# A change to a kernel

A Trainium2 kernel in raw Bass. Each change is traced through the code before it is run; then its result is given, and at the end why.

## The inputs

From the reference program:

~~~python
kernel_name = 'mk_seq_preln_d1_jaxref_r8_88c9b0'
~~~

The reference program's inputs, by name, type and shape:

~~~text
L0_attn_x: float32 [2, 512, 256]
L0_attn_W_qkv: float32 [6144, 256]
L0_attn_conv_w: float32 [6144, 4]
L0_attn_W_ab: float32 [32, 256]
L0_attn_b_ab: float32 [32]
L0_attn_W_g: float32 [2048, 256]
L0_attn_W_o: float32 [256, 2048]
L0_ffn_Wr: float32 [256, 12]
L0_ffn_br: float32 [12]
L0_ffn_w1: float32 [12, 256, 640]
L0_ffn_b1: float32 [12, 640]
L0_ffn_w2: float32 [12, 640, 256]
L0_ffn_b2: float32 [12, 256]
L0_ffn_Wp1: float32 [256, 128]
L0_ffn_bp1: float32 [128]
L0_ffn_Wp2: float32 [128, 1]
L0_ffn_bp2: float32 [1]
~~~

## The kernel

This version passes the check below. Parts that the changes do not touch are left out, as marked.

~~~python
from contextlib import ExitStack
import numpy as np
import concourse.bass as bass
# ... lines 4 to 9 stand in the diff
P = 128
B, SEQ, D = 2, 512, 256
TOK = B * SEQ
NT = TOK // P
NC = SEQ // P
KD = D // P
HEADS = 16
TAPS = 4
HG = 2
GROUPS = HEADS // HG
M = HG * NT
BLK = 32
NB = P // BLK
E, TOPK, I = 12, 3, 640
KI = I // P
LN_EPS = 1e-5
NORM_EPS2 = 1e-24
STREAMS = HG * B
# ... lines 28 to 33 left out
def block_kernel(nc, x, wqkvg, convw, wab, bab, wo, wr, br, w1, b1, w2, b2, wp1, bp1, wp2, bp2, out):
    with ExitStack() as ctx:
        def sb(name, shape, dt=F32):
            return ctx.enter_context(nc.sbuf_tensor(name, shape, dt))
        def sem(name):
            return ctx.enter_context(nc.semaphore(name))
        bank = [ctx.enter_context(nc.psum_tensor(f"bank{i}", [P, 512], F32)) for i in range(8)]
        decay_dram = nc.dram_tensor("decay_rows", [HEADS, TOK], F32).ap()
        chunk_decay_dram = nc.dram_tensor("chunk_decay_rows", [HEADS, NT], F32).ap()
        lower_dram = nc.dram_tensor("lower_blocks", [NB, M, BLK, BLK], F32).ap()
        invT_dram = nc.dram_tensor("inverse_blocks_t", [NB, M, BLK, BLK], F32).ap()
        inv_dram = nc.dram_tensor("inverse_blocks", [NB, M, BLK, BLK], F32).ap()
        resid = sb("resid", [P, NT, D])
        normedT = sb("normedT", [P, KD, TOK])
        ident = sb("ident", [P, P])
        ones = sb("ones", [P, P])
        stats = sb("stats", [P, NT, 6])
# ... lines 51 to 130 stand in the diff
            step(s)
# ... lines 132 to 138 stand in the diff
                                            ALU.subtract, ALU.mult)
            return s
        def wait_alone(eng, what, value):
            value = eng.to_reg(value)
            eng.wait_ge(consts, 9)
            eng.wait_ge(what, value)
        w_in = [sem("w_in_head0"), sem("w_in_head1")]
        decay_in = [sem("decay_in_b0"), sem("decay_in_b1")]
# ... lines 147 to 163 left out
        inverted = sem("inverted")
        inverse_t = sem("inverse_t")
        inv_out, inv_in = sem("inv_out"), sem("inv_in")
        merge_mm = sem("merge_mm")
        merge_v, merge_s = sem("merge_v"), sem("merge_s")
        ks_done, rhs_done, y_done, y_copied = sem("ks_done"), sem("rhs_done"), sem("y_done"), sem("y_copied")
        gain_done, inner_done, inner_scaled = sem("gain_done"), sem("inner_done"), sem("inner_scaled")
        o_done, state_done = sem("o_done"), sem("state_done")
# ... lines 172 to 181 stand in the diff
        ab_ready, ab_z, ab_exp, ab_sig = sem("ab_ready"), sem("ab_z"), sem("ab_exp"), sem("ab_sig")
        rows_ready, rows_sb, decay_cols, chunk_in = sem("rows_ready"), sem("rows_sb"), sem("decay_cols"), sem("chunk_in")
        dram_rows, decay_sb = sem("dram_rows"), sem("decay_sb")
        step1 = sem("step1")
        with nc.Block() as block:
            @block.sync
            def _(sp):
                sp.dma_start(resid[:, :, :], x.rearrange("(n p) d -> p n d", p=P)).then_inc(in_x, 16)
                sp.dma_start(wab_sb[:, :, :], wab).then_inc(in_small, 16)
                sp.dma_start(bab_sb[:, :], bab.partition_broadcast(P)).then_inc(in_small, 16)
# ... lines 192 to 195 left out
                sp.dma_start(chunk_decay[:, :, :], chunk_decay_dram.partition_broadcast(P)).then_inc(chunk_in, 16)
                sp.wait_ge(chunk_in, 16)
            @block.gpsimd
            def _(pool):
# ... lines 200 to 202 left out
                nc.gpsimd.memset(half[:, :], 0.5).then_inc(consts, 1)
                nc.gpsimd.memset(conv_far[:, :, :], 0.0).then_inc(consts, 1)
                nc.gpsimd.memset(invT[:, :, :], 0.0).then_inc(consts, 1)
                nc.gpsimd.memset(inv_low[:, :, :], 0.0).then_inc(consts, 1)
# ... lines 207 to 212 left out
            @block.vector
            def _(dve):
                count = [0]
                def step(ins):
                    count[0] += 1
                    ins.then_inc(step1, 1)
                    dve.wait_ge(step1, count[0])
# ... lines 220 to 226 stand in the diff
                dve.wait_ge(ab_ready, 1)
                dve.wait_ge(in_small, 32)
                nc.vector.tensor_tensor(alpha_beta[:, :, :], bank[4][:, 0:NT * 32].rearrange("p (n h) -> p n h", n=NT),
                                        bab_sb[:, :].unsqueeze(1).to_broadcast([P, NT, 32]), ALU.add).then_inc(ab_z, 1)
                dve.wait_ge(ab_exp, 1)
                step(nc.vector.tensor_scalar(alpha_beta[:, :, :], alpha_beta[:, :, :], 1.0, None, ALU.add))
                nc.vector.reciprocal(alpha_beta[:, :, :], alpha_beta[:, :, :]).then_inc(ab_sig, 1)
                dve.wait_ge(rows_ready, 1)
                for k in range(2):
                    s = nc.vector.tensor_copy(alpha_rows[:, k * 512:(k + 1) * 512], bank[5 + k][0:HEADS, :])
# ... lines 237 to 244 left out
                nc.vector.tensor_tensor_scan(decay_rows, reset_rows, impulse_rows, 0.0, ALU.mult, ALU.add).then_inc(rows_sb, 1)
# ... lines 246 to 253 left out
            def _(act):
                act.wait_ge(consts, 9)
                act.wait_ge(var_ready, 1)
                nc.scalar.activation(rstd[:, :].unsqueeze(2), mean_var[:, :, 1:2], ACT.Sqrt, bias=eps_col[:, :]).then_inc(std_ready, 1)
                act.wait_ge(ab_z, 1)
                nc.scalar.activation(alpha_beta[:, :, :], alpha_beta[:, :, :], ACT.Exp, scale=-1.0).then_inc(ab_exp, 1)
            @block.tensor
            def _(pe):
                pe.wait_ge(consts, 9)
                pe.wait_ge(normed_ready, 1)
                for k in range(KD):
                    for n in range(NT):
                        b_no = 2 * k + n // 4
# ... lines 267 to 290 left out
        def until(eng, what, per, g, k, alone=False):
            if isinstance(g, int) and g * per + k <= 0:
                return
            (wait_alone if alone else type(eng).wait_ge)(eng, what, g * per + (k + 1))
        def tokens(b, c=None):
            return slice(b * SEQ, (b + 1) * SEQ) if c is None else slice(b * SEQ + c * P, b * SEQ + (c + 1) * P)
# ... lines 297 to 302 left out
        with nc.Block() as block:
            @block.sync
            def _(sp):
                def load_w(g, hh):
                    sp.dma_start(w_sb[:, hh, :, :, :], wqkvg[bass.ds(g * HG + hh, 1)].squeeze(0)).then_inc(w_in[hh], 16)
                    sp.dma_start(cw_sb[:, hh, :, :], convw[bass.ds(g * HG + hh, 1)].squeeze(0)).then_inc(w_in[hh], 16)
# ... lines 309 to 311 left out
                def during_front(g, last, sub_g, back_g):
# ... lines 313 to 328 left out
                    sp.wait_ge(blocks_out, g * (16 * NB) + 16 * NB)
# ... lines 330 to 344 left out
                def load_wo(g, par):
                    until(sp, wo_added, 4, g, 0)
                    sp.dma_start(wo_sb[:, par, :, :], wo[bass.ds(g * HG, HG)].rearrange("h e d -> e h d")).then_inc(wo_in, 16)
# ... lines 348 to 365 left out
            def _(pe):
# ... lines 367 to 458 left out
                def back(g, par):
# ... lines 460 to 464 left out
                    for i in range(SLOTS + 3):
# ... lines 466 to 471 left out
                        if 1 <= i <= SLOTS:
# ... lines 473 to 484 left out
                            nc.tensor.matmul(bank[j % 3][:, 0:P], invT[:, m, :], rhs, start=True, stop=True).then_inc(y_done, 1)
# ... lines 486 to 510 left out
                    for n in range(NT):
# ... lines 512 to 514 left out
                        if n % 2:
                            s.then_inc(wo_done, 1)
# ... lines 517 to 530 left out
            def _(act):
                def turn_inverse(g):
                    until(act, inverted, 1, g, 1)
                    nc.scalar.copy(sub_in, sub_inv.rearrange("p a b -> p b a")).then_inc(inverse_t, 1)
                def front(g, par, sub_g):
                    def outer_taps(u):
# ... lines 537 to 545 left out
                        nc.scalar.activation(conv[:, u % 2, :], bank[typ][:, :], ACT.Copy,
                                             scale=cw_sb[:, hh, typ, 3:4]).then_inc(far_done, 1)
                        until(act, near_done, 3 * PAIRS, g, max(u - 1, 0))
                        nc.scalar.activation(conv_far[:, u % 2, 3:512], bank[typ][:, 0:509], ACT.Copy,
                                             scale=cw_sb[:, hh, typ, 0:1]).then_inc(far_done, 1)
                    def silu(u):
# ... lines 552 to 556 left out
                        dst = (qT[:, par, hh, tokens(b)], kT[:, par, hh, tokens(b)], vT[:, p % 2, :])[typ]
                        nc.scalar.activation(dst, conv[:, u % 2, :], ACT.Silu).then_inc(silu_done, 1)
                        if typ == 2:
                            until(act, proj_done, 4 * PAIRS, g, 4 * p + 4)
                            nc.scalar.activation(gated[:, par, hh, tokens(b)], bank[3][:, :], ACT.Silu).then_inc(silu_done, 1)
# ... lines 562 to 578 left out
                def merge(g):
                    until(act, merge_mm, 8, g, 2)
                    nc.scalar.mul(cross[96:128, :, 0:32], blocks_of(bank[2][96:128, :], 32), -1.0).then_inc(merge_s, 1)
                    until(act, merge_mm, 8, g, 3)
                    nc.scalar.copy(inv64[32:64, :, 0:32], blocks_of(bank[6][32:64, :], 32)).then_inc(merge_s, 1)
                    until(act, merge_mm, 8, g, 6)
                    nc.scalar.mul(cross[64:128, 8:16, :], blocks_of(bank[5][64:128, :], 64), -1.0).then_inc(merge_s, 1)
                    until(act, merge_mm, 8, g, 8)
                    nc.scalar.copy(invT[0:64, 8:16, 64:128], blocks_of(bank[0][0:64, :], 64)).then_inc(merge_s, 1)
                def back(g, par):
                    def inner(i):
# ... lines 590 to 592 left out
                        nc.scalar.activation(o_sb[:, i % 2, :], bank[3 + i % 2][:, 0:P], ACT.Copy,
                                             scale=qk_scales[:, par, hh, b * NC + c, 1:2]).then_inc(inner_scaled, 1)
                    for i in range(SLOTS + 1):
                        if i < SLOTS:
                            until(act, y_done, SLOTS, g, i + 1)
                            until(act, inner_done, SLOTS, g, max(i - 1, 0))
                            nc.scalar.copy(y_sb[:, i % 2, :], bank[i % 3][:, 0:P]).then_inc(y_copied, 1)
# ... lines 600 to 615 left out
            def _(pool):
                def front(g, par):
                    def add_outer(u):
                        until(pool, far_done, 6 * PAIRS, g, 2 * u + 2)
                        nc.gpsimd.tensor_tensor(conv[:, u % 2, :], conv[:, u % 2, :], conv_far[:, u % 2, :],
                                                ALU.add).then_inc(near_done, 1)
                    def square(p):
                        hh, b = divmod(p, B)
                        for qk, src in enumerate((qT, kT)):
# ... lines 625 to 627 left out
                            nc.gpsimd.tensor_tensor(squares[:, qk, :], s, s, ALU.mult).then_inc(squared, 1)
                    def roots(p):
                        until(pool, sums_read, PAIRS, g, p + 1)
                        until(pool, post_v, PAIRS, g, p)
                        nc.gpsimd.tensor_tensor(norms[:, 1, :], norms[:, 0, :], half[:, :], ALU.pow).then_inc(rooted, 1)
                    def impulse(p):
# ... lines 634 to 636 left out
                        nc.gpsimd.tensor_tensor(decayed[:, :, :], ident[:, :].unsqueeze(1).to_broadcast([P, NC, P]),
                                                qk_scales[:, par, hh, b * NC:(b + 1) * NC, 3:4].to_broadcast([P, NC, P]),
                                                ALU.mult).then_inc(impulses, 1)
# ... lines 640 to 655 left out
                    nc.gpsimd.memset(sub_inv.rearrange("p a b -> p (a b)")[:, 0:BLK * BLK:BLK + 1], 1.0).then_inc(cleared, 1)
# ... lines 657 to 662 left out
            def _(dve):
                def substitute(g, k):
                    s, part = divmod(k, 2)
# ... lines 666 to 678 left out
                    ins.then_inc(*((sub_step, 1) if k < SUB_STEPS - 1 else (inverted, 1)))
                def front(g, par, sub_g):
                    count = [0]
                    def step(ins):
                        count[0] += 1
                        ins.then_inc(front_step, 1)
                        until(dve, front_step, FRONT_STEPS, g, count[0])
                    def inner_taps(u):
# ... lines 687 to 692 left out
                        nc.vector.scalar_tensor_tensor(conv[:, u % 2, 2:512], bank[typ][:, 0:510],
                                                       cw_sb[:, hh, typ, 1:2], conv[:, u % 2, 2:512],
                                                       ALU.mult, ALU.add).then_inc(conv_done, 1)
                    def scales(p):
# ... lines 697 to 699 left out
                        nc.vector.tensor_scalar(norms[:, 0, :], bank[4][:, 0:8], NORM_EPS2, None, ALU.max).then_inc(sums_read, 1)
                        until(dve, sums_read, PAIRS, g, p + 1)
                        step(nc.vector.reciprocal(sc[:, :, 3:4], norms[:, 0, NC:2 * NC].unsqueeze(2)))
                        nc.vector.tensor_tensor(sc[:, :, 3:4], sc[:, :, 3:4],
                                                alpha_beta[:, b * NC:(b + 1) * NC, bass.ds(g * HG + (HEADS + hh), 1)],
                                                ALU.mult).then_inc(scaled, 1)
# ... lines 706 to 712 left out
                    def chunk_mats(p):
                        hh, b = divmod(p, B)
                        until(dve, impulses, PAIRS, g, p + 1)
                        dve.wait_ge(decay_in[b], g * (16 * HG) + 16 * (hh + 1))
                        step(nc.vector.tensor_tensor_scan(decayed[:, :, :].rearrange("p c t -> p (c t)"), decay_bc[:, b, :],
                                                          decayed[:, :, :].rearrange("p c t -> p (c t)"), 0.0, ALU.mult, ALU.add))
                        for c2 in range(2):
                            until(dve, products, 2 * PAIRS, g, 2 * p + c2 + 1)
                            m = hh * NT + b * NC + 2 * c2
                            nc.vector.tensor_tensor(masks[:, par, m:m + 2, :, :],
                                                    bank[6 + c2][:, :].rearrange("p (c a t) -> p c a t", c=2, a=2),
                                                    decayed[:, 2 * c2:2 * c2 + 2, :].unsqueeze(2).to_broadcast([P, 2, 2, P]),
                                                    ALU.mult).then_inc(post_m, 1)
                        until(dve, turned_k, PAIRS, g, p + 1)
                        nc.vector.tensor_tensor(vk[:, par, 1, hh, b * NC:(b + 1) * NC, :],
                                                bank[4][:, :].rearrange("p (c e) -> p c e", c=NC),
                                                decayed[:, :, P - 1:P].to_broadcast([P, NC, P]), ALU.mult).then_inc(post_k, 1)
# ... lines 730 to 751 left out
                def merge(g):
                    until(dve, merge_mm, 8, g, 1)
                    nc.vector.tensor_scalar(cross[32:64, :, 0:32], blocks_of(bank[0][32:64, :], 32), -1.0, None, ALU.mult).then_inc(merge_v, 1)
                    until(dve, merge_mm, 8, g, 3)
                    nc.vector.tensor_copy(invT[0:32, :, 32:64], blocks_of(bank[4][0:32, :], 32)).then_inc(merge_v, 1)
                    until(dve, merge_mm, 8, g, 4)
                    nc.vector.tensor_copy(invT[64:96, :, 96:128], blocks_of(bank[1][64:96, :], 32)).then_inc(merge_v, 1)
                    until(dve, merge_mm, 8, g, 5)
                    nc.vector.tensor_scalar(cross[64:128, 0:8, :], blocks_of(bank[3][64:128, :], 64), -1.0, None, ALU.mult).then_inc(merge_v, 1)
                    until(dve, merge_mm, 8, g, 7)
                    nc.vector.tensor_copy(invT[0:64, 0:8, 64:128], blocks_of(bank[7][0:64, :], 64)).then_inc(merge_v, 1)
                def back(g, par, sub_g):
                    def right_side(i):
# ... lines 765 to 768 left out
                        nc.vector.scalar_tensor_tensor(rhs_sb[:, i % 2, :], bank[i % 3][:, 0:P],
                                                       neg_decay[:, n, bass.ds(g * HG + hh, 1)], vk[:, par, 0, hh, n, :],
                                                       ALU.mult, ALU.add).then_inc(rhs_done, 1)
                    def gain(i):
                        c, s_no, hh, b, m = slot(i)
                        until(dve, gain_done, KS_SLOTS, g, i + 1)
                        if c == 0:
                            nc.vector.tensor_copy(state[:, s_no, :], bank[5][:, 0:P]).then_inc(state_done, 1)
                        else:
                            nc.vector.scalar_tensor_tensor(state[:, s_no, :], state[:, s_no, :],
                                                           chunk_decay[:, bass.ds(g * HG + hh, 1), b * NC + c], bank[5][:, 0:P],
                                                           ALU.mult, ALU.add).then_inc(state_done, 1)
                    def outputs(i):
                        c, s_no, hh, b, m = slot(i)
                        until(dve, inner_scaled, SLOTS, g, i + 1)
                        nc.vector.scalar_tensor_tensor(o_sb[:, i % 2, :], bank[3 + i % 2][:, P:2 * P],
                                                       qk_scales[:, par, hh, b * NC + c, 2:3], o_sb[:, i % 2, :],
                                                       ALU.mult, ALU.add).then_inc(o_done, 1)
                    def gate(c):
                        until(dve, o_turned, SLOTS, g, 4 * c + 4)
                        v = gated[:, par, :, :].rearrange("p h (b t) -> p h b t", b=B)[:, :, :, c * P:(c + 1) * P]
                        nc.vector.tensor_tensor(v, v, bank[6 + c % 2][:, :].rearrange("p (h b t) -> p h b t", h=HG, b=B),
                                                ALU.mult).then_inc(o_gated, 1)
# ... lines 792 to 803 left out
                    for q in range(4):
# ... lines 805 to 808 left out
                        nc.vector.tensor_tensor(resid[:, 2 * q:2 * q + 2, :], resid[:, 2 * q:2 * q + 2, :],
                                                bank[q][:, :].rearrange("p (n d) -> p n d", n=2), ALU.add).then_inc(wo_added, 1)
# ... lines 811 to 813 left out
                with dve.Fori(0, GROUPS // 2 - 1) as it:
                    for half_no in range(2):
                        g = it * 2 + half_no
                        front(g + 1, 1 - half_no, g)
                        merge(g)
                        back(g, half_no, g + 1)
                front(LAST, 1, LAST - 1)
                merge(LAST - 1)
                back(LAST - 1, 0, LAST)
                for k in range(SUB_STEPS - SUB_FRONT, SUB_STEPS):
# ... lines 824 to 884 stand in the diff
                pe.wait_ge(turned_sb3, 4)
                pe.wait_ge(e_small, 128)
                for n in range(NT):
                    for k in range(KD):
# ... lines 889 to 894 stand in the diff
                for n in range(NT):
                    s = nc.tensor.transpose(bank[6 + n // 4][0:E, (n % 4) * P:(n % 4 + 1) * P], token_w[:, n, :], ident[:, :])
# ... lines 897 to 925 stand in the diff
                            s = nc.tensor.matmul(bank[0][:, k * B + b:k * B + b + 1], acc[:, b * NC + c, k * P:(k + 1) * P], ones[:, 0:1],
                                                 start=c == 0, stop=c == NC - 1)
                s.then_inc(pool_mm, 1)
                pe.wait_ge(pool_sb, 1)
                for k in range(KD):
                    s = nc.tensor.matmul(bank[1][:, 0:B], wp1_sb[:, k, :], pooled[:, k * B:(k + 1) * B], start=k == 0, stop=k == KD - 1)
                s.then_inc(hid_mm, 1)
                pe.wait_ge(hid_sb, 1)
                nc.tensor.matmul(bank[2][:, 0:B], wp2_bc, hidden, start=True, stop=True).then_inc(phi_mm, 1)
# ... lines 935 to 950 stand in the diff
                step(nc.vector.tensor_tensor(logits, bank[4][:, 0:NT * E].rearrange("p (n e) -> p n e", n=NT),
                                             br_sb.unsqueeze(1).to_broadcast([P, NT, E]), ALU.add))
                step(nc.vector.tensor_reduce(row_max, logits, AX.X, ALU.max))
                nc.vector.tensor_tensor(logits, logits, row_max.unsqueeze(2).to_broadcast([P, NT, E]), ALU.subtract).then_inc(shifted, 1)
                dve.wait_ge(exped, 1)
                step(nc.vector.tensor_reduce(row_sum, probs, AX.X, ALU.add))
                step(nc.vector.reciprocal(row_inv, row_sum))
                step(nc.vector.tensor_tensor(probs, probs, row_inv.unsqueeze(2).to_broadcast([P, NT, E]), ALU.mult))
                for n in range(NT):
                    s = nc.vector.max(top8[:, n, :], probs[:, n, :])
                step(s)
                for n in range(NT):
                    s = nc.vector.max_index(top_idx[:, n, :], top8[:, n, :], probs[:, n, :])
                step(s)
                nc.vector.tensor_copy(top_no, top_idx[:, :, :])
                nc.vector.tensor_tensor(top_w, top8[:, :, 0:TOPK], top8[:, :, 0:1].to_broadcast([P, NT, TOPK]), ALU.subtract).then_inc(top_shift, 1)
                dve.wait_ge(top_exp, 1)
                step(nc.vector.tensor_reduce(top_sum, top_w, AX.X, ALU.add))
                step(nc.vector.reciprocal(top_sum, top_sum))
                step(nc.vector.tensor_tensor(top_w, top_w, top_sum.unsqueeze(2).to_broadcast([P, NT, TOPK]), ALU.mult))
                dve.wait_ge(expert_no_ready, 1)
                for k in range(TOPK):
                    one = pick_one if k else picked[:, :, 0:E]
                    step(nc.vector.tensor_tensor(one, expert_no.unsqueeze(1).to_broadcast([P, NT, E]),
                                                 top_no[:, :, k:k + 1].to_broadcast([P, NT, E]), ALU.is_equal))
                    if k:
                        step(nc.vector.tensor_tensor(picked[:, :, 0:E], picked[:, :, 0:E], pick_one, ALU.add))
                        step(nc.vector.tensor_tensor(pick_one, pick_one, top_w[:, :, k:k + 1].to_broadcast([P, NT, E]), ALU.mult))
                        step(nc.vector.tensor_tensor(picked[:, :, E:2 * E], picked[:, :, E:2 * E], pick_one, ALU.add))
# ... lines 980 to 985 stand in the diff
                step(nc.vector.tensor_tensor(expert_w[:, E:2 * E], bank[5][:, E:2 * E], expert_w[:, 0:E], ALU.mult))
                nc.vector.tensor_tensor(token_w, picked[:, :, 0:E], expert_w[:, E:2 * E].unsqueeze(1).to_broadcast([P, NT, E]),
                                        ALU.mult).then_inc(weights_ready, 1)
                dve.wait_ge(wT_ready, 1)
                for k in range(2):
                    s = nc.vector.tensor_copy(token_wT[0:E, k * 512:(k + 1) * 512], bank[6 + k][0:E, :])
# ... lines 992 to 1008 stand in the diff
                nc.vector.tensor_scalar(hidden, bank[1][:, 0:B], bp1_sb, 0.0, ALU.add, ALU.max).then_inc(hid_sb, 1)
                dve.wait_ge(phi_mm, 1)
                nc.vector.tensor_scalar(phi, bank[2][:, 0:B], bp2_sb, None, ALU.add).then_inc(phi_z, 1)
                dve.wait_ge(phi_exp, 1)
                step(nc.vector.tensor_scalar(phi, phi, 1.0, None, ALU.add))
                step(nc.vector.reciprocal(phi, phi))
                step(nc.vector.tensor_scalar(phi, phi, 0.7, -0.8, ALU.is_gt, ALU.mult))
                step(nc.vector.tensor_scalar(phi, phi, 1.0, None, ALU.add))
                for n in range(NT):
                    nc.vector.scalar_tensor_tensor(resid[:, n, :], acc[:, n, :], phi[:, n // NC:n // NC + 1], resid[:, n, :],
                                                   ALU.mult, ALU.add).then_inc(final, 1)
# ... lines 1020 to 1056 left out
~~~

## The check

Each version is built for the chip and then run in the instruction-level simulator with its race detector on. The run must end, and the outputs must be finite and agree with the reference within bounds. A version can fail by a data race, a semaphore race, a deadlock, NaN or inf, wrong values, a read of memory that it has not written, or a refusal by the build. The simulator fills memory that was never written with NaN and refuses most reads of bytes that still belong to an earlier tile.

## Change 1, to the kernel above

~~~diff
--- before.py
+++ after.py
@@ -4,6 +4,7 @@
 from concourse import mybir
 F32 = mybir.dt.float32
 U32 = mybir.dt.uint32
+F32R = mybir.dt.float32r
 ALU = mybir.AluOpType
 ACT = mybir.ActivationFunctionType
 AX = mybir.AxisListType
@@ -51,80 +52,53 @@
         mean_var = sb("mean_var", [P, NT, 2])
         rstd = sb("rstd", [P, NT])
         eps_col = sb("eps_col", [P, 1])
-        wab_sb = sb("wab_sb", [P, KD, 2 * HEADS])
-        bab_sb = sb("bab_sb", [P, 2 * HEADS])
-        alpha_beta = sb("alpha_beta", [P, NT, 2 * HEADS])
-        decay_from_start = sb("decay_from_start", [P, NT, HEADS])
-        neg_decay = sb("neg_decay", [P, NT, HEADS])
-        chunk_decay = sb("chunk_decay", [P, HEADS, NT])
-        qT = sb("qT", [P, 2, HG, TOK])
-        kT = sb("kT", [P, 2, HG, TOK])
-        gated = sb("gated", [P, 2, HG, TOK])
-        vk = sb("vk", [P, 2, 2, HG, NT, P])
-        masks = sb("masks", [P, 2, M, 2, P])
-        invT = sb("invT", [P, M, P])
-        inv_low = sb("inv_low", [P, M, 64])
+        attention_memory = ctx.enter_context(ExitStack())
+        def att_sb(name, shape, dt=F32):
+            return attention_memory.enter_context(nc.sbuf_tensor(name, shape, dt))
+        wab_sb = att_sb("wab_sb", [P, KD, 2 * HEADS])
+        bab_sb = att_sb("bab_sb", [P, 2 * HEADS])
+        alpha_beta = att_sb("alpha_beta", [P, NT, 2 * HEADS])
+        decay_from_start = att_sb("decay_from_start", [P, NT, HEADS])
+        neg_decay = att_sb("neg_decay", [P, NT, HEADS])
+        chunk_decay = att_sb("chunk_decay", [P, HEADS, NT])
+        qT = att_sb("qT", [P, 2, HG, TOK])
+        kT = att_sb("kT", [P, 2, HG, TOK])
+        gated = att_sb("gated", [P, 2, HG, TOK])
+        vk = att_sb("vk", [P, 2, 2, HG, NT, P])
+        masks = att_sb("masks", [P, 2, M, 2, P])
+        invT = att_sb("invT", [P, M, P])
+        inv_low = att_sb("inv_low", [P, M, 64])
         inv64 = inv_low[0:64, :, :]
         inv32 = inv_low[64:96, :, 0:BLK]
-        state = sb("state", [P, STREAMS, P])
-        qk_scales = sb("qk_scales", [P, 2, HG, NT, 4])
-        w_sb = sb("w_sb", [P, 2, KD, 4, P])
-        cw_sb = sb("cw_sb", [P, 2, 3, TAPS])
-        decay_bc = sb("decay_bc", [P, B, SEQ])
-        wo_sb = sb("wo_sb", [P, 2, HG, D])
-        conv = sb("conv", [P, 2, 512])
-        conv_far = sb("conv_far", [P, 2, 512])
-        vT = sb("vT", [P, 2, 512])
-        squares = sb("squares", [P, 2, 512])
-        decayed = sb("decayed", [P, NC, P])
-        norms = sb("norms", [P, 2, 8])
-        half = sb("half", [P, 8])
-        rhs_sb = sb("rhs_sb", [P, 2, P])
-        y_sb = sb("y_sb", [P, 2, P])
-        o_sb = sb("o_sb", [P, 2, P])
-        blocks = sb("blocks", [NB * M, 2, BLK, BLK])
+        state = att_sb("state", [P, STREAMS, P])
+        qk_scales = att_sb("qk_scales", [P, 2, HG, NT, 4])
+        w_sb = att_sb("w_sb", [P, 2, KD, 4, P])
+        cw_sb = att_sb("cw_sb", [P, 2, 3, TAPS])
+        decay_bc = att_sb("decay_bc", [P, B, SEQ])
+        wo_sb = att_sb("wo_sb", [P, 2, HG, D])
+        conv = att_sb("conv", [P, 2, 512])
+        conv_far = att_sb("conv_far", [P, 2, 512])
+        vT = att_sb("vT", [P, 2, 512])
+        squares = att_sb("squares", [P, 2, 512])
+        decayed = att_sb("decayed", [P, NC, P])
+        norms = att_sb("norms", [P, 2, 8])
+        half = att_sb("half", [P, 8])
+        rhs_sb = att_sb("rhs_sb", [P, 2, P])
+        y_sb = att_sb("y_sb", [P, 2, P])
+        o_sb = att_sb("o_sb", [P, 2, P])
+        blocks = att_sb("blocks", [NB * M, 2, BLK, BLK])
         sub_in, sub_inv = blocks[:, 0, :, :], blocks[:, 1, :, :]
-        cross = sb("cross", [P, M, 64])
-        sub_tmp = sb("sub_tmp", [P, 256])
+        cross = att_sb("cross", [P, M, 64])
+        sub_tmp = att_sb("sub_tmp", [P, 256])
         qT_flat = qT[:, :, :, :].rearrange("p s a b -> p (s a b)")
         kT_flat = kT[:, :, :, :].rearrange("p s a b -> p (s a b)")
         alpha_rows, reset_rows, impulse_rows, decay_rows = (qT_flat[0:HEADS, k * TOK:(k + 1) * TOK] for k in range(4))
         chunk_end_rows = kT_flat[0:HEADS, 0:NT]
-        w1_sb = [v[:, 0:KD * I].rearrange("p (k i) -> p k i", k=KD) for v in (qT_flat, kT_flat)]
-        w2_sb = [v[:, KD * I:KD * I + KI * D].rearrange("p (k d) -> p k d", k=KI) for v in (qT_flat, kT_flat)]
-        hT = [masks[:, :, :, :, :].rearrange("p s m a t -> p (s m a t)")[:, 0:KI * TOK].rearrange("p (k t) -> p k t", k=KI),
-              vk[:, :, :, :, :, :].rearrange("p s a h n t -> p (s a h n t)")[:, 0:KI * TOK].rearrange("p (k t) -> p k t", k=KI)]
-        gated_flat = gated[:, :, :, :].rearrange("p s h t -> p (s h t)")
-        acc = gated_flat[:, 0:NT * D].rearrange("p (n d) -> p n d", n=NT)
-        normed = gated_flat[:, NT * D:2 * NT * D].rearrange("p (n d) -> p n d", n=NT)
-        small = vk[:, :, :, :, :, :].rearrange("p s a h n t -> p (s a h n t)")[:, KI * TOK:]
-        def carve():
-            at = [0]
-            def take(*shape):
-                n = int(np.prod(shape))
-                v = small[:, at[0]:at[0] + n]
-                at[0] += n
-                if len(shape) == 2:
-                    v = v.rearrange("p (a b) -> p a b", a=shape[0])
-                return v
-            return take
-        take = carve()
-        wr_sb, br_sb = take(KD, E), take(E)
-        b1_sb, b2_sb = take(E, KI), take(D)
-        wp1_sb, bp1_sb, wp2_sb, bp2_sb = take(KD, P), take(1), take(1), take(1)
-        wp2_bc = take(P)
-        expert_no = take(E)
-        logits, probs = take(NT, E), take(NT, E)
-        row_max, row_sum, row_inv = take(NT), take(NT), take(NT)
-        top8, top_no, top_w = take(NT, 8), take(NT, 8), take(NT, TOPK)
-        top_sum = take(NT)
-        picked = take(NT, 2 * E)
-        pick_one = take(NT, E)
-        pick_sum, expert_w = take(2 * E), take(2 * E)
-        token_w = take(NT, E)
-        token_wT = take(TOK)
-        pooled, hidden, phi = take(2 * KD), take(B), take(B)
-        top_idx = ctx.enter_context(nc.sbuf_tensor("top_idx", [P, NT, 8], U32))
+        normed = gated[:, :, :, :].rearrange("p s h t -> p (s h t)")[:, 0:NT * D].rearrange("p (n d) -> p n d", n=NT)
+        def matmul_parts(out, lhs, rhs, first, last):
+            for i, (a, b) in enumerate(((0, 0), (0, 1), (1, 0))):
+                s = nc.tensor.matmul(out, lhs[a], rhs[b], start=first and i == 0, stop=last and i == 2)
+            return s
         def layernorm(dve, step):
             for n in range(NT):
                 s = nc.vector.bn_stats(stats[:, n, :], resid[:, n, :])
@@ -132,7 +106,7 @@
             for n in range(NT):
                 s = nc.vector.bn_aggr(mean_var[:, n, :], stats[:, n, :])
             return s
-        def apply_norm(dve, step):
+        def apply_norm(dve, step, normed):
             step(nc.vector.reciprocal(rstd[:, :], rstd[:, :]))
             for n in range(NT):
                 s = nc.vector.tensor_scalar(normed[:, n, :], resid[:, n, :], mean_var[:, n, 0:1], rstd[:, n:n + 1],
@@ -172,10 +146,13 @@
         o_turned, o_gated = sem("o_turned"), sem("o_gated")
         wo_done, wo_added = sem("wo_done"), sem("wo_added")
         front_step, sub_step = sem("front_step"), sem("sub_step")
+        h_mm, y_mm, y_acc = sem("h_mm"), sem("y_mm"), sem("y_acc")
+        w_high, w_split = sem("w_high"), sem("w_split")
+        h_relu, h_split = sem("h_relu"), sem("h_split")
         by_group = (proj_done, far_done, near_done, conv_done, silu_done, squared, sums_done, sums_read, rooted, scaled, impulses,
                     turned_v, turned_k, products, post_v, post_k, post_m, cleared, inverted, inverse_t, merge_mm, merge_v, merge_s,
                     ks_done, rhs_done, y_done, y_copied, gain_done, inner_done, inner_scaled, o_done, state_done, o_turned, o_gated,
-                    wo_done, wo_added, front_step, sub_step)
+                    wo_done, wo_added, front_step, sub_step, h_mm, h_relu, h_split, y_mm, y_acc, w_high, w_split)
         in_x, in_small = sem("in_x"), sem("in_small")
         consts, var_ready, std_ready, normed_ready = sem("consts"), sem("var_ready"), sem("std_ready"), sem("normed_ready")
         turned, turned_sb = sem("turned"), sem("turned_sb")
@@ -220,7 +197,7 @@
                 dve.wait_ge(in_x, 16)
                 layernorm(dve, step).then_inc(var_ready, 1)
                 dve.wait_ge(std_ready, 1)
-                apply_norm(dve, step).then_inc(normed_ready, 1)
+                apply_norm(dve, step, normed).then_inc(normed_ready, 1)
                 for k in range(4):
                     dve.wait_ge(turned, k + 1)
                     nc.vector.tensor_copy(normedT[:, k // 2, (k % 2) * 512:(k % 2 + 1) * 512], bank[k][:, :]).then_inc(turned_sb, 1)
@@ -824,61 +801,144 @@
                     substitute(LAST, k)
                 merge(LAST)
                 back(LAST, 1, None)
-        e_small, e_w = sem("e_small"), [sem("e_w_even"), sem("e_w_odd")]
+        attention_memory.close()
+        def moe_sb(name, shape, dt=F32):
+            return sb(name, shape, dt)[tuple(slice(None) for _ in shape)]
+        acc = moe_sb("acc", [P, NT, D])
+        normed_x = moe_sb("normed_x", [P, NT, D])
+        w1_raw, w2_raw = ([moe_sb(f"{w}_raw{par}", shape) for par in range(2)] for w, shape in (("w1", [P, KD, I]), ("w2", [P, KI, D])))
+        w1_sb, w2_sb = ([[moe_sb(f"{w}_{part}{par}", shape, F32R) for part in ("high", "low")] for par in range(2)]
+                        for w, shape in (("w1", [P, KD, I]), ("w2", [P, KI, D])))
+        hT = [[moe_sb(f"hT_{part}{par}", [P, KI, SEQ], F32R) for part in ("high", "low")] for par in range(2)]
+        h_raw = moe_sb("h_raw", [P, 4, SEQ])
+        x_parts = [moe_sb(f"x_{part}", [P, KD, TOK], F32R) for part in ("high", "low")]
+        wr_sb, br_sb = moe_sb("wr_sb", [P, KD, E]), moe_sb("br_sb", [P, E])
+        b1_sb, b2_sb = moe_sb("b1_sb", [P, E, KI]), moe_sb("b2_sb", [P, D])
+        wp1_sb, bp1_sb, wp2_sb, bp2_sb = moe_sb("wp1_sb", [P, KD, P]), moe_sb("bp1_sb", [P, 1]), moe_sb("wp2_sb", [P, 1]), moe_sb("bp2_sb", [P, 1])
+        wp2_bc = moe_sb("wp2_bc", [P, P])
+        expert_no = moe_sb("expert_no", [P, E])
+        logits, probs = moe_sb("logits", [P, NT, E]), moe_sb("probs", [P, NT, E])
+        row_max, row_sum, row_inv = moe_sb("row_max", [P, NT]), moe_sb("row_sum", [P, NT]), moe_sb("row_inv", [P, NT])
+        top8, top_no, top_w = moe_sb("top8", [P, NT, 8]), moe_sb("top_no", [P, NT, 8]), moe_sb("top_w", [P, NT, TOPK])
+        top_idx = moe_sb("top_idx", [P, NT, 8], U32)
+        top_sum = moe_sb("top_sum", [P, NT])
+        picked = moe_sb("picked", [P, NT, 2 * E])
+        pick_one = moe_sb("pick_one", [P, NT, E])
+        pick_sum, expert_w = moe_sb("pick_sum", [P, 2 * E]), moe_sb("expert_w", [P, 2 * E])
+        token_w = moe_sb("token_w", [P, NT, E])
+        token_wT = moe_sb("token_wT", [P, TOK])
+        pooled, hidden, phi = moe_sb("pooled", [P, 2 * KD]), moe_sb("hidden", [P, B]), moe_sb("phi", [P, B])
+        e_small = sem("e_small")
+        w1_in, w2_in = [sem("w1_in_even"), sem("w1_in_odd")], [sem("w2_in_even"), sem("w2_in_odd")]
         var3, std3, normed3, turned3, turned_sb3 = sem("var3"), sem("std3"), sem("normed3"), sem("turned3"), sem("turned_sb3")
         logits_ready, shifted, exped, top_shift, top_exp = sem("logits_ready"), sem("shifted"), sem("exped"), sem("top_shift"), sem("top_exp")
         picks, pick_sums, weights_ready, wT_ready, wT_sb = sem("picks"), sem("pick_sums"), sem("weights_ready"), sem("wT_ready"), sem("wT_sb")
         bias_mm, bias_sb = sem("bias_mm"), sem("bias_sb")
         expert_no_ready = sem("expert_no_ready")
-        h_mm, h_sb, y_mm, y_acc = sem("h_mm"), sem("h_sb"), sem("y_mm"), sem("y_acc")
+        x_high, x_split = sem("x_high"), sem("x_split")
         pool_mm, pool_sb, hid_mm, hid_sb, phi_mm, phi_z, phi_exp = (sem("pool_mm"), sem("pool_sb"), sem("hid_mm"), sem("hid_sb"),
                                                                     sem("phi_mm"), sem("phi_z"), sem("phi_exp"))
         final, stored = sem("final"), sem("stored")
         step3 = sem("step3")
-        H_PER, Y_PER = 2 * KI, NT
+        UNITS, PAIR_UNITS = 2 * E, 4
+        H_PER, Y_PER = KI, NC
+        LAST_PAIR = E // 2 - 1
         with nc.Block() as block:
             @block.sync
             def _(sp):
+                def load_expert(pair, par):
+                    e = pair * 2 + par
+                    until(sp, w_split, 2, e - 1, -1)
+                    sp.dma_start(w1_raw[par], w1[bass.ds(e, 1)].squeeze(0).rearrange("(k p) i -> p k i", p=P)).then_inc(w1_in[par], 16)
+                    until(sp, w_split, 2, e - 1, 0)
+                    sp.dma_start(w2_raw[par], w2[bass.ds(e, 1)].squeeze(0).rearrange("(k p) d -> p k d", p=P)).then_inc(w2_in[par], 16)
                 small_loads = [(wr_sb, wr), (br_sb, br.partition_broadcast(P)), (b1_sb, b1), (b2_sb[0:E, :], b2),
                                (wp1_sb, wp1), (bp1_sb, bp1), (wp2_sb, wp2), (bp2_sb, bp2.partition_broadcast(P))]
-                for dst, src in small_loads:
+                for i, (dst, src) in enumerate(small_loads):
                     sp.dma_start(dst, src).then_inc(e_small, 16)
-                with sp.Fori(0, E // 2) as pair:
+                    if i == 2:
+                        load_expert(0, 0)
+                load_expert(0, 1)
+                with sp.Fori(1, E // 2) as pair:
                     for par in range(2):
-                        sp.wait_ge(y_mm, pair * 2 * Y_PER if par == 1 else pair * 2 * Y_PER)
-                        sp.dma_start(w1_sb[par], w1[bass.ds(pair * 2 + par, 1)].squeeze(0).rearrange("(k p) i -> p k i", p=P)).then_inc(e_w[par], 16)
-                        sp.dma_start(w2_sb[par], w2[bass.ds(pair * 2 + par, 1)].squeeze(0).rearrange("(k p) d -> p k d", p=P)).then_inc(e_w[par], 16)
+                        load_expert(pair, par)
                 sp.wait_ge(final, NT)
                 sp.dma_start(out.rearrange("(n p) d -> p n d", p=P), resid[:, :, :]).then_inc(stored, 16)
                 sp.wait_ge(stored, 16)
             @block.gpsimd
             def _(pool):
+                def high_parts(pair, par):
+                    until(pool, h_mm, 2 * H_PER, pair * 2 + par - 1, 0)
+                    pool.wait_ge(w1_in[par], pair * 16 + 16)
+                    nc.gpsimd.tensor_copy(w1_sb[par][0], w1_raw[par]).then_inc(w_high, 1)
+                    until(pool, y_mm, 2 * Y_PER, pair * 2 + par - 1, 0)
+                    pool.wait_ge(w2_in[par], pair * 16 + 16)
+                    nc.gpsimd.tensor_copy(w2_sb[par][0], w2_raw[par]).then_inc(w_high, 1)
                 nc.gpsimd.iota(expert_no, pattern=[[1, E]], base=0, channel_multiplier=0,
                                allow_small_or_imprecise_dtypes=True).then_inc(expert_no_ready, 1)
+                pool.wait_ge(w1_in[0], 16)
+                nc.gpsimd.tensor_copy(w1_sb[0][0], w1_raw[0]).then_inc(w_high, 1)
+                for k in range(4):
+                    w = slice((k % 2) * 512, (k % 2 + 1) * 512)
+                    pool.wait_ge(turned_sb3, k + 1)
+                    pool.wait_ge(x_high, k + 1)
+                    nc.gpsimd.tensor_tensor(x_parts[1][:, k // 2, w], normedT[:, k // 2, w], x_parts[0][:, k // 2, w],
+                                            ALU.subtract).then_inc(x_split, 1)
+                pool.wait_ge(w2_in[0], 16)
+                nc.gpsimd.tensor_copy(w2_sb[0][0], w2_raw[0]).then_inc(w_high, 1)
+                high_parts(0, 1)
+                with pool.Fori(1, E // 2) as pair:
+                    for par in range(2):
+                        high_parts(pair, par)
             @block.scalar
             def _(act):
                 act.wait_ge(var3, 1)
                 nc.scalar.activation(rstd[:, :].unsqueeze(2), mean_var[:, :, 1:2], ACT.Sqrt, bias=eps_col[:, :]).then_inc(std3, 1)
+                for k in range(4):
+                    act.wait_ge(turned3, k + 1)
+                    nc.scalar.copy(x_parts[0][:, k // 2, (k % 2) * 512:(k % 2 + 1) * 512], bank[k][:, :]).then_inc(x_high, 1)
                 act.wait_ge(shifted, 1)
                 nc.scalar.activation(probs, logits, ACT.Exp).then_inc(exped, 1)
                 act.wait_ge(top_shift, 1)
                 nc.scalar.activation(top_w, top_w, ACT.Exp).then_inc(top_exp, 1)
+                def hidden_units(pair, q):
+                    for k in range(KI):
+                        until(act, h_split, PAIR_UNITS * H_PER, pair, max(q * H_PER + k - 3, 0), alone=True)
+                        until(act, h_mm, PAIR_UNITS * H_PER, pair, q * H_PER + k + 1, alone=True)
+                        nc.scalar.activation(h_raw[:, (q * KI + k) % 4, :], bank[(q * KI + k) % 4][:, :], ACT.Relu,
+                                             bias=b1_sb[:, bass.ds(pair * 2 + q // 2, 1), k])
+                        nc.scalar.activation(hT[q % 2][0][:, k, :], bank[(q * KI + k) % 4][:, :], ACT.Relu,
+                                             bias=b1_sb[:, bass.ds(pair * 2 + q // 2, 1), k]).then_inc(h_relu, 1)
+                act.wait_ge(e_small, 128)
                 with act.Fori(0, E // 2) as pair:
-                    for par in range(2):
-                        for r in range(H_PER):
-                            k, half_no = divmod(r, 2)
-                            wait_alone(act, h_mm, pair * 2 * H_PER + par * H_PER + r + 1)
-                            nc.scalar.activation(hT[par][:, k, half_no * 512:(half_no + 1) * 512], bank[r % 4][:, :], ACT.Relu,
-                                                 bias=b1_sb[:, bass.ds(pair * 2 + par, 1), k]).then_inc(h_sb, 1)
+                    for q in range(PAIR_UNITS):
+                        hidden_units(pair, q)
                 act.wait_ge(phi_z, 1)
                 nc.scalar.activation(phi, phi, ACT.Exp, scale=-1.0).then_inc(phi_exp, 1)
             @block.tensor
             def _(pe):
+                def first_product(pair, q):
+                    until(pe, w_split, 4, pair, 2 * (q // 2) + 1)
+                    for k in range(KI):
+                        until(pe, h_relu, PAIR_UNITS * H_PER, pair, max(q * H_PER + k - 3, 0))
+                        for kd in range(KD):
+                            s = matmul_parts(bank[(q * KI + k) % 4][:, :], [w[:, kd, k * P:(k + 1) * P] for w in w1_sb[q // 2]],
+                                             [x[:, kd, tokens(q % 2)] for x in x_parts], kd == 0, kd == KD - 1)
+                        s.then_inc(h_mm, 1)
+                def second_product(pair, q):
+                    until(pe, w_split, 4, pair, 2 * (q // 2) + 2)
+                    until(pe, h_split, PAIR_UNITS * H_PER, pair, (q + 1) * H_PER)
+                    for n in range(NC):
+                        until(pe, y_acc, PAIR_UNITS * Y_PER, pair, max(q * Y_PER + n - 3, 0))
+                        for k in range(KI):
+                            s = matmul_parts(bank[4 + n][:, 0:D], [h[:, k, n * P:(n + 1) * P] for h in hT[q % 2]],
+                                             [w[:, k, :] for w in w2_sb[q // 2]], k == 0, k == KI - 1)
+                        s.then_inc(y_mm, 1)
                 pe.wait_ge(normed3, 1)
                 for k in range(KD):
                     for n in range(NT):
                         b_no = 2 * k + n // 4
-                        s = nc.tensor.transpose(bank[b_no][:, (n % 4) * P:(n % 4 + 1) * P], normed[:, n, k * P:(k + 1) * P],
+                        s = nc.tensor.transpose(bank[b_no][:, (n % 4) * P:(n % 4 + 1) * P], normed_x[:, n, k * P:(k + 1) * P],
                                                 ident[:, :])
                         if n % 4 == 3:
                             s.then_inc(turned3, 1)
@@ -889,6 +949,8 @@
                         s = nc.tensor.matmul(bank[4][:, n * E:(n + 1) * E], normedT[:, k, n * P:(n + 1) * P], wr_sb[:, k, :],
                                              start=k == 0, stop=k == KD - 1)
                 s.then_inc(logits_ready, 1)
+                pe.wait_ge(x_split, 4)
+                first_product(0, 0)
                 pe.wait_ge(picks, 1)
                 nc.tensor.matmul(bank[5][:, 0:2 * E], ones[:, :], pick_sum, start=True, stop=True).then_inc(pick_sums, 1)
                 pe.wait_ge(weights_ready, 1)
@@ -897,29 +959,20 @@
                 s.then_inc(wT_ready, 1)
                 pe.wait_ge(wT_sb, 1)
                 for n in range(NT):
-                    s = nc.tensor.matmul(bank[n // 2][:, (n % 2) * D:(n % 2 + 1) * D], token_wT[0:E, n * P:(n + 1) * P], b2_sb[0:E, :],
+                    s = nc.tensor.matmul(bank[4 + n // 2][:, (n % 2) * D:(n % 2 + 1) * D], token_wT[0:E, n * P:(n + 1) * P], b2_sb[0:E, :],
                                          start=True, stop=True)
                     if n % 2:
                         s.then_inc(bias_mm, 1)
                 pe.wait_ge(bias_sb, 4)
-                with pe.Fori(0, E // 2) as pair:
-                    for par in range(2):
-                        pe.wait_ge(e_w[par], pair * 32 + 32)
-                        for r in range(H_PER):
-                            k, half_no = divmod(r, 2)
-                            pe.wait_ge(h_sb, pair * 2 * H_PER + max(par * H_PER + r - 3, 0))
-                            for kd in range(KD):
-                                s = nc.tensor.matmul(bank[r % 4][:, :], w1_sb[par][:, kd, k * P:(k + 1) * P],
-                                                     normedT[:, kd, half_no * 512:(half_no + 1) * 512], start=kd == 0, stop=kd == KD - 1)
-                            s.then_inc(h_mm, 1)
-                        pe.wait_ge(h_sb, pair * 2 * H_PER + (par + 1) * H_PER)
-                        for n in range(NT):
-                            pe.wait_ge(y_acc, pair * 2 * Y_PER + max(par * Y_PER + n - 3, 0))
-                            for k in range(KI):
-                                s = nc.tensor.matmul(bank[4 + n % 4][:, 0:D], hT[par][:, k, n * P:(n + 1) * P], w2_sb[par][:, k, :],
-                                                     start=k == 0, stop=k == KI - 1)
-                            s.then_inc(y_mm, 1)
-                pe.wait_ge(y_acc, E * Y_PER)
+                with pe.Fori(0, LAST_PAIR) as pair:
+                    for q in range(PAIR_UNITS):
+                        first_product(pair + (q + 1) // PAIR_UNITS, (q + 1) % PAIR_UNITS)
+                        second_product(pair, q)
+                for q in range(PAIR_UNITS):
+                    if q < PAIR_UNITS - 1:
+                        first_product(LAST_PAIR, q + 1)
+                    second_product(LAST_PAIR, q)
+                until(pe, y_acc, Y_PER, UNITS, 0)
                 for k in range(KD):
                     for b in range(B):
                         for c in range(NC):
@@ -935,16 +988,35 @@
             @block.vector
             def _(dve):
                 count = [0]
+                def low_part(low, whole, high):
+                    return nc.vector.tensor_tensor(low, whole, high, ALU.subtract)
+                def weights(pair, par, which):
+                    until(dve, w_high, 4, pair, 2 * par + which + 1)
+                    low_part((w1_sb, w2_sb)[which][par][1], (w1_raw, w2_raw)[which][par], (w1_sb, w2_sb)[which][par][0]).then_inc(w_split, 1)
+                def hidden_units(pair, q):
+                    for k in range(KI):
+                        until(dve, h_relu, PAIR_UNITS * H_PER, pair, q * H_PER + k + 1)
+                        low_part(hT[q % 2][1][:, k, :], h_raw[:, (q * KI + k) % 4, :], hT[q % 2][0][:, k, :]).then_inc(h_split, 1)
+                def accumulate(pair, q):
+                    for n in range(NC):
+                        done = q * Y_PER + n
+                        until(dve, y_mm, PAIR_UNITS * Y_PER, pair, done + 1)
+                        until(dve, y_acc, PAIR_UNITS * Y_PER, pair, max(done - NT + 1, 0))
+                        row = (q % 2) * NC + n
+                        nc.vector.scalar_tensor_tensor(acc[:, row, :], bank[4 + n][:, 0:D],
+                                                       token_w[:, row, bass.ds(pair * 2 + q // 2, 1)], acc[:, row, :],
+                                                       ALU.mult, ALU.add).then_inc(y_acc, 1)
                 def step(ins):
                     count[0] += 1
                     ins.then_inc(step3, 1)
                     dve.wait_ge(step3, count[0])
                 layernorm(dve, step).then_inc(var3, 1)
                 dve.wait_ge(std3, 1)
-                apply_norm(dve, step).then_inc(normed3, 1)
+                apply_norm(dve, step, normed_x).then_inc(normed3, 1)
                 for k in range(4):
                     dve.wait_ge(turned3, k + 1)
                     nc.vector.tensor_copy(normedT[:, k // 2, (k % 2) * 512:(k % 2 + 1) * 512], bank[k][:, :]).then_inc(turned_sb3, 1)
+                weights(0, 0, 0)
                 dve.wait_ge(e_small, 128)
                 nc.vector.tensor_copy(wp2_bc, wp2_sb.to_broadcast([P, P]))
                 dve.wait_ge(logits_ready, 1)
@@ -980,6 +1052,8 @@
                     else:
                         step(nc.vector.tensor_tensor(picked[:, :, E:2 * E], one, top_w[:, :, 0:1].to_broadcast([P, NT, E]), ALU.mult))
                 nc.vector.tensor_reduce(pick_sum, picked.rearrange("p n e -> p e n"), AX.X, ALU.add).then_inc(picks, 1)
+                hidden_units(0, 0)
+                weights(0, 0, 1)
                 dve.wait_ge(pick_sums, 1)
                 step(nc.vector.tensor_scalar(expert_w[:, 0:E], bank[5][:, 0:E], 1.0, None, ALU.max))
                 step(nc.vector.reciprocal(expert_w[:, 0:E], expert_w[:, 0:E]))
@@ -992,17 +1066,19 @@
                 s.then_inc(wT_sb, 1)
                 for q in range(4):
                     dve.wait_ge(bias_mm, q + 1)
-                    nc.vector.tensor_copy(acc[:, 2 * q:2 * q + 2, :], bank[q][:, :].rearrange("p (n d) -> p n d", n=2)).then_inc(bias_sb, 1)
+                    nc.vector.tensor_copy(acc[:, 2 * q:2 * q + 2, :], bank[4 + q][:, :].rearrange("p (n d) -> p n d", n=2)).then_inc(bias_sb, 1)
                 dve.wait_ge(bias_sb, 4)
-                with dve.Fori(0, E // 2) as pair:
-                    for par in range(2):
-                        for n in range(NT):
-                            done = par * Y_PER + n
-                            dve.wait_ge(y_mm, pair * 2 * Y_PER + done + 1)
-                            dve.wait_ge(y_acc, pair * 2 * Y_PER + max(done - NT + 1, 0))
-                            nc.vector.scalar_tensor_tensor(acc[:, n, :], bank[4 + n % 4][:, 0:D],
-                                                           token_w[:, n, bass.ds(pair * 2 + par, 1)], acc[:, n, :],
-                                                           ALU.mult, ALU.add).then_inc(y_acc, 1)
+                with dve.Fori(0, LAST_PAIR) as pair:
+                    for q in range(PAIR_UNITS):
+                        weights(pair + (q // 2 + 1) // 2, (q // 2 + 1) % 2, q % 2)
+                        hidden_units(pair + (q + 1) // PAIR_UNITS, (q + 1) % PAIR_UNITS)
+                        accumulate(pair, q)
+                for q in range(PAIR_UNITS):
+                    if q < 2:
+                        weights(LAST_PAIR, 1, q)
+                    if q < PAIR_UNITS - 1:
+                        hidden_units(LAST_PAIR, q + 1)
+                    accumulate(LAST_PAIR, q)
                 dve.wait_ge(pool_mm, 1)
                 nc.vector.tensor_scalar(pooled, bank[0][:, 0:2 * KD], 1.0 / SEQ, None, ALU.mult).then_inc(pool_sb, 1)
                 dve.wait_ge(hid_mm, 1)
~~~

### Trace

1. The diff in order.
 - F32R alias added.
 - Attention buffers move from `sb` to `att_sb` on a nested `attention_memory` stack; the carved views (`w1_sb`, `hT`, `acc`, `small`) go; `normed` stays as a view of `gated`; `matmul_parts` issues three matmuls per product (high·high, high·low, low·high).
 - `apply_norm` takes `normed`.
 - Semaphores `h_mm, y_mm, y_acc, w_high, w_split, h_relu, h_split` join `by_group`.
 - After attention, `attention_memory.close()`, then `moe_sb` buffers, F32R for split parts.
 - Sync loads per expert; Pool makes high parts and x low parts; ScalarE makes x high, `h_raw` and hT high; VectorE makes low parts and accumulates; PE runs `first_product` on banks 0-3 and `second_product` on banks 4-7; bias moves to banks 4-7.

2. Space. Attention, per partition in floats: qT, kT, gated 4096 each = 12288; vk 2·2·2·8·128 = 8192; masks 2·16·2·128 = 8192; the passing code held these. MoE: acc 2048, normed_x 2048, w1_raw 2·1280, w2_raw 2·1280, w1_sb 4·1280, w2_sb 4·1280, hT 4·2560 = 10240, h_raw 2048, x_parts 2·2048 = 4096. Sum: 4096+5120+10240+10240+2048+4096 = 35840 floats, 143360 bytes. Small buffers: 24+12+60+256+256+3+128+12+192+24+64+64+24+64+8+192+96+48+96+1024 and a few, about 2700 floats, 10.8 KB. Persistent: resid 2048, normedT 2048, ident, ones 256: about 17.6 KB. Total about 172 KB, under 208 KiB. Space closes.

3. Does closing a nested stack free in stack order? `attention_memory` is entered after `eps_col`; `att_sb` tensors are the last SBUF allocations printed; later `sb` calls follow the close. Left-out lines 147 to 163 sit among semaphores. The old `top_idx` was allocated after, and is now gone. The close at the end, a second time, is empty. Order holds.

4. Reused bytes: does any attention access remain in flight when the third block writes? The blocks are `with nc.Block()`, and the second ends before the close. In the passing code the MoE views overlaid qT, kT, vk and masks across the same border, with sync loading `small` as its first instruction. New overlays include conv, w_sb and others, whose last accesses belong to engine instructions or to loads that consumers waited for. Whether the Block end orders all engines is shown by that older reuse, in which `sp.dma_start(wr_sb...)` overwrote vk with no wait. The new loads have the same position. The same reuse existed for PE/ACT/DVE reads. DRAM stores such as `blocks_out` are waited on at `sp.wait_ge(blocks_out, ...)`. Closed.

5. `half` and `eps_col`: `eps_col` stays on `sb` and is read by Sqrt in block three. `half` is read only in `roots`. `ones` and `ident` stay. Closed.

6. Loads. `load_expert(0,0)`: `until(sp, w_split, 2, -1, -1)` is int, -2-1 ≤ 0, returns. `load_expert(0,1)`: e=1, `until(w_split,2,0,-1)`: returns; then k=0: 0 ≤ 0 returns. Pair 1 par 0, e=2: per 2·(e-1)+0 = 2·1+(−1+1) = 2, then 3. Here is the question: w1_raw[0] is reused after expert 0's split. w_split order: `weights(0,0,0)`→1, `weights(0,0,1)`→2, expert 1: 3, 4. Loading w1 of e=2 needs w_split ≥ 1; the wait is 2·1+0 = 2. Loading w2 needs ≥ 2; the wait is 3. Pool reads of raw precede VectorE's low part by `w_high`. Safe. For par 1, e=3: wait 4 and 5, needing 3 and 4. Safe.

7. `until` values: the wait is g·per+k+1, with the call's k written as the count in some calls. `until(pe, w_split, 4, pair, 2*(q//2)+1)` would then mean 4·pair+2 for q=0, yet the need is 1. For `first_product(0,0)` w_split must be 2: but VectorE issues `weights(0,0,1)` only after `hidden_units(0,0)`, which needs h_relu, which needs h_mm from `first_product(0,0)`. That would be a cycle if k+1 is the reading. Check against other calls: `until(act, y_done, SLOTS, g, i + 1)` for slot i, `until(dve, products, 2*PAIRS, g, 2*p+c2+1)` and `until(act, merge_mm, 8, g, 8)` with 8 per group: k there is a count, and a wait for 8g+9 would deadlock in the passing code at the last group. So the printed `g * per + (k + 1)` must be squared with that. The two agree if the `by_group` semaphores start at 1. Lines 207 to 212 that would set this are left out, but a merge wait beyond eight increments could not otherwise end. So `until` waits for a count of g·per+k. This corrects step 6: e=2 waits for counts 1 and 2, exactly the need; e=3 waits for 3 and 4. The cycle vanishes: `first_product(0,0)` needs count 1.

8. Every new `by_group` name is waited on through `until` only; `x_high`, `x_split` and `bias_sb` are outside the tuple and use plain `wait_ge`. No mixing.

9. Start-up. PE: transposes, logits, `x_split` 4, then `first_product(0,0)`, chunk 4 needing h_relu 1. ACT reaches `hidden_units` after `shifted` and `top_shift`, which rest on the logits and on nothing from `first_product`. VectorE runs `hidden_units(0,0)` after `picks`, which PE awaits only later. ACT chunk 4 needs h_split 1. No cycle.

10. Loop trips. DVE q=0..3 makes weights (pair,1,0), (pair,1,1), (pair+1,0,0), (pair+1,0,1). Pool for e=2 needs h_mm 10 and y_mm 8; PE has them after q=0 and q=1, while DVE wants w_high 5 and 6 at q=2 and q=3. `second_product(0,1)` needs h_split 10, made at DVE q=0, and y_acc 1..4, made by `accumulate(0,0)`. Last pair 5: DVE makes par 1 at q=0,1 and hidden units 1..3; PE ends at y_acc 4·24 = 96. Counts match.

11. Are hT high parts overwritten early? Unit 2 writes hT[0] after h_mm of unit 2, issued behind `second_product` of unit 0; the Trainium skill's TensorE page states matmuls complete in program order. h_raw slot r%4 waits h_split r-3; 20 chunks per pair is a multiple of 4. The h_raw activation carries no increment, but the following activation on the FIFO ScalarE queue does. Low weights follow `w_high`, itself behind h_mm or y_mm.

12. Banks. Banks 0-3: the DVE and ACT copies finish before `x_split` 4. Banks 4-7: logits, pick sums and token transposes are read before `wT_sb`; bias reads end at `bias_sb` 4. One open point: `nc.scalar.copy(x_parts[0]..., bank[k])` and DVE's `tensor_copy(normedT..., bank[k])` both start at turned3 k+1, unordered. The Trainium skill's PSUM page reports that reads by two engines of one bank and quadrant collide on silicon. Both are reads, so no bytes are raced; whether the simulator counts read against read is not shown. This stays a risk.

13. F32R operands: each part is written as F32R by an engine that may write SBUF (ScalarE, GpSimd, VectorE); GpSimd reads only SBUF. Both matmul operands are F32R, output fp32 in PSUM, N of 512 or 256. Three products drop only low·low, and the router stays fp32, so picks do not change. `b1_sb` is behind `e_small` 128 on ACT, and `b2_sb` behind PE's same wait.

14. Weighing: counts, slots and buffers close, the riskiest overwrite being hT, closed by h_mm order. The unordered pair of reads in step 12 is the one place that might be refused, and the builder's treatment of F32R is a lesser one. The forecast is a pass.

Verdict before the run: it passes the check (chance of passing: 70 in 100).

### Result

The version failed with a data race.

~~~text
PsumBankConflict: PSUM bank conflict (core 0): Activation READ(bank0) and the earlier DVE READ(bank0) both use PSUM bank 0, partitions 0-31, and nothing orders them: the earlier instruction is DVE instruction #1435 and engine Activation is only synchronized with DVE instructions through #1434.
Prior Instruction I-8387 : DVE TensorCopy wait:S[turned3]>=1 out=[dt.float32@normedT_set:[[2048, 128], [1, 512]]] in=[dt.float32@bank0_set:[[512, 128], [1, 512]]]  update:S[turned_sb3]++1
Current Instruction I-7123 : ACT TensorCopy wait:S[turned3]>=1 out=[dt.float32r@x_high_set:[[2048, 128], [1, 512]]] in=[dt.float32@bank0_set:[[512, 128], [1, 512]]]  update:S[x_high]++1
~~~

## Trying a fix

Step 12's open point is the fault: Activation's I-7123 and DVE's I-8387 both read bank0 after turned3>=1. ScalarE needs DVE's read finished, which turned_sb3 signals for each bank; delaying ScalarE leaves DVE's copies unchanged. The one loop covers all four banks.

~~~diff
--- before.py
+++ after.py
@@ -896,5 +896,5 @@
                 nc.scalar.activation(rstd[:, :].unsqueeze(2), mean_var[:, :, 1:2], ACT.Sqrt, bias=eps_col[:, :]).then_inc(std3, 1)
                 for k in range(4):
-                    act.wait_ge(turned3, k + 1)
+                    act.wait_ge(turned_sb3, k + 1)
                     nc.scalar.copy(x_parts[0][:, k // 2, (k % 2) * 512:(k % 2 + 1) * 512], bank[k][:, :]).then_inc(x_high, 1)
                 act.wait_ge(shifted, 1)
~~~

Each ScalarE copy now follows the VectorE copy of the same bank, and that copy follows the transposes. VectorE waits for nothing from ScalarE in its four copies, so no cycle appears; x_high, x_split and every count stay the same. PE rewrites banks 0-3 only after x_split reaches 4. What remains is a second fault hidden behind this early stop: F32R handling, the reused attention memory, or the by_group counts, whose setup is left out. A pass is likely. Chance of passing: 82 in 100.

The patched version passed the check.

The run confirms that no race or count fault is left that the check reports; the patched version was not run on a chip. The patch cures the fault: ScalarE's read of bank k now comes after VectorE's read of it. It gives up only the overlap of those two reads. F32R, the reused attention memory and the `by_group` counts, which the forecast left open, raised no message.

## Why change 1 failed

The rule that decides the case comes from the message and from the PSUM page of the Trainium skill: two engines on one bank and 32-partition quadrant need an order, reads against reads included. Before the change, VectorE was the only reader of banks 0-3 at this place.

A chip would be harmed when the reads overlap, as two reads released by one semaphore can: that page records `PSUM_COLLISION`, status 1004 and mostly wrong data for such reads.

The trace in hindsight. Step 12 found the right pair, and said that both copies "start at turned3 k+1, unordered". It then judged "Both are reads, so no bytes are raced; whether the simulator counts read against read is not shown", and left the place as a risk. The PSUM page that the step cites includes ScalarE read with VectorE read and says that colliding readers get wrong data, so the pair was a hazard on the chip whatever the simulator counts. The check as printed does not name PSUM bank conflicts; that its race detector counts them is shown by the message.

Step 14 named that place as the one that might be refused and still forecast a pass, although the lack of an order is plain in the code. Recounted, these numbers stand: 35840 floats in step 2, the `until` counts as corrected in step 7, and 96 for `y_acc` in step 10. The reading of `until` in step 7 is inferred from its calls, since the lines that would set the `by_group` semaphores are left out. The patched version keeps all three and passed.

To carry over. When a change adds a second engine that accesses a PSUM bank and 32-partition quadrant, check that something orders the two accesses, for example one engine's wait on the other's completion semaphore. A shared wait on the producer alone does not order them, and two reads of one bank and quadrant can still collide.
